# A change to a kernel

A Trainium2 kernel in raw Bass. Each change is traced through the code before it is run; then its result is given, and at the end why.

## The inputs

The reference program's inputs, by name, type and shape:

~~~text
x: float32 [1, 128, 128]
ctx_1024: float32 [1, 2048, 128]
mask_Bx1x1xS2_if1: int32 [1, 1, 1, 2048]
L0_xattn_w_sim: float32 [384]
L0_xattn_b_sim: float32 [1]
L0_xattn_W_qv: float32 [512, 128]
L0_xattn_b_qv: float32 [128]
L0_attn_Wq: float32 [128, 128]
L0_attn_bq: float32 [128]
L0_attn_Wk: float32 [128, 128]
L0_attn_bk: float32 [128]
L0_attn_Wv: float32 [128, 128]
L0_attn_bv: float32 [128]
L0_attn_Wo: float32 [128, 128]
L0_attn_bo: float32 [128]
L0_ffn_q_w: float32 [128, 128]
L0_ffn_q_b: float32 [128]
L0_ffn_k_w: float32 [128, 64]
L0_ffn_k_b: float32 [64]
L0_ffn_v_w: float32 [128, 64]
L0_ffn_v_b: float32 [64]
L0_ffn_o_w: float32 [128, 128]
L0_ffn_o_b: float32 [128]
L0_ffn_router_w: float32 [128, 8]
L0_ffn_router_b: float32 [8]
L0_ffn_w1: float32 [8, 128, 256]
L0_ffn_b1: float32 [8, 256]
L0_ffn_w2: float32 [8, 256, 128]
L0_ffn_b2: float32 [8, 128]
L1_xattn_Wq: float32 [128, 128]
L1_xattn_bq: float32 [128]
L1_xattn_Wk: float32 [128, 128]
L1_xattn_bk: float32 [128]
L1_xattn_Wv: float32 [128, 128]
L1_xattn_bv: float32 [128]
L1_xattn_Wo: float32 [128, 128]
L1_xattn_bo: float32 [128]
L1_attn_qkv_weight: float32 [384, 128]
L1_attn_proj_weight: float32 [128, 128]
L1_attn_proj_bias: float32 [128]
L1_ffn_q_nw: float32 [255, 128]
L1_ffn_q_nb: float32 [255]
L1_ffn_q_w1: float32 [256, 128, 16]
L1_ffn_q_b1: float32 [256, 16]
L1_ffn_q_w2: float32 [256, 16, 128]
L1_ffn_q_b2: float32 [256, 128]
L1_ffn_k_nw: float32 [255, 128]
L1_ffn_k_nb: float32 [255]
L1_ffn_k_w1: float32 [256, 128, 16]
L1_ffn_k_b1: float32 [256, 16]
L1_ffn_k_w2: float32 [256, 16, 128]
L1_ffn_k_b2: float32 [256, 128]
L1_ffn_v_nw: float32 [255, 128]
L1_ffn_v_nb: float32 [255]
L1_ffn_v_w1: float32 [256, 128, 16]
L1_ffn_v_b1: float32 [256, 16]
L1_ffn_v_w2: float32 [256, 16, 128]
L1_ffn_v_b2: float32 [256, 128]
L1_ffn_f_nw: float32 [255, 128]
L1_ffn_f_nb: float32 [255]
L1_ffn_f_w1: float32 [256, 128, 16]
L1_ffn_f_b1: float32 [256, 16]
L1_ffn_f_w2: float32 [256, 16, 128]
L1_ffn_f_b2: float32 [256, 128]
L2_xattn_W_q: float32 [128, 128]
L2_xattn_W_k: float32 [128, 128]
L2_xattn_W_v: float32 [128, 128]
L2_xattn_W_o: float32 [128, 128]
L2_xattn_b_o: float32 [128]
L2_attn_Wqkv: float32 [384, 128]
L2_attn_Wout: float32 [128, 128]
L2_attn_Wpos: float32 [16, 4]
L2_attn_coeffs: float32 [4, 101]
L2_ffn_ln1_scale: float32 [128]
L2_ffn_ln1_bias: float32 [128]
L2_ffn_w_qkv: float32 [128, 384]
L2_ffn_b_qkv: float32 [384]
L2_ffn_w_attnproj: float32 [128, 128]
L2_ffn_b_attnproj: float32 [128]
L2_ffn_ln2_scale: float32 [128]
L2_ffn_ln2_bias: float32 [128]
L2_ffn_w_gate: float32 [128, 8]
L2_ffn_b_gate: float32 [8]
L2_ffn_w_fc: float32 [8, 128, 512]
L2_ffn_b_fc: float32 [8, 512]
L2_ffn_w_fcproj: float32 [8, 512, 128]
L2_ffn_b_fcproj: float32 [8, 128]
L3_xattn_w_kv: float32 [128, 2048]
L3_xattn_w_q: float32 [128, 1024]
L3_xattn_w_out1: float32 [1024, 128]
L3_xattn_w_out2: float32 [128, 128]
L3_xattn_gamma: float32 [128]
L3_attn_Wq: float32 [128, 128]
L3_attn_Wk: float32 [128, 128]
L3_attn_Wv: float32 [128, 128]
L3_attn_Wm1: float32 [32, 128]
L3_attn_bm1: float32 [32]
L3_attn_Wm2: float32 [16, 32]
L3_attn_bm2: float32 [16]
L3_attn_Wproj: float32 [128, 128]
L3_attn_Wfc: float32 [512, 128]
L3_attn_Wcp: float32 [128, 512]
L3_ffn_conf_w: float32 [8, 128]
L3_ffn_conf_b: float32 [8]
L3_ffn_gate_w: float32 [8, 512, 128]
L3_ffn_up_w: float32 [8, 512, 128]
L3_ffn_down_w: float32 [8, 128, 512]
L3_ffn_wealth: float32 [8]
~~~

## The kernel

This version passes the check below. Parts that the changes do not touch are left out, as marked.

~~~python
from contextlib import ExitStack
import numpy as np
import concourse.bass as bass
from concourse import mybir
F32 = mybir.dt.float32
BF16 = mybir.dt.bfloat16
F32R = mybir.dt.float32r
I32 = mybir.dt.int32
ALU = mybir.AluOpType
ACT = mybir.ActivationFunctionType
AX = mybir.AxisListType
P = 128
CTX = 2048
KT_N = CTX // P
BANK = 512
NB = CTX // BANK
H = 16
E = 8
# ... lines 19 to 36 left out
LEAD = 14
# ... lines 38 to 44 stand in the diff
         ("hm4", H), ("bm8", P), ("bm4", P), ("before", E * E), ("gather", 15 * 16),
         ("flip", P), ("hm32", 4), ("hm32m", 4), ("strip", 2 * P - 8),
# ... lines 47 to 60 left out
W_B = [("l2x_q", 4 * P), ("l2x_k", P), ("l2x_v", P), ("l2x_o", P), ("l2a_qkv", 3 * P), ("l2a_o", P),
       ("l2f_qkv", 3 * P), ("l2f_p", P), ("l2f_g", E), ("l3x_q", 8 * P), ("l3x_k", 8 * P), ("l3x_v", 8 * P),
       ("l3x_o1", 8 * P), ("l3x_o2", P)]
W_C = [("q", P), ("k", P), ("v", P), ("m1", 32), ("m2", H), ("p", P), ("fc", 4 * P), ("cp", 4 * P), ("conf", E)]
# ... lines 65 to 69 left out
STAGES = ("l0x", "l0a", "l0f", "l1x", "l1a", "l1f", "l2x", "l2a", "l2f", "l3x", "l3a", "l3f")
def width(pack):
    return sum(n for _, n in pack)
class Steps:
    def __init__(self, sem):
        self.sem, self.order, self.value, self.taken = sem, [], {}, 0
    def plan(self, *names):
        for n in names:
            assert n not in self.value, n
            self.order.append(n)
            self.value[n] = len(self.order)
    def at(self, name):
        return self.value[name]
    def now(self, name):
        assert self.order[self.taken] == name, (self.order[self.taken], name)
        self.taken += 1
        return 1
def build(nc, dram, out, scratch):
    ctx = ExitStack()
    with ctx:
# ... lines 90 to 93 left out
        ps = ctx.enter_context(nc.psum_tensor("banks", [P, 8, BANK], F32))
        tiles = {n: sb("p_" + n, [P, width(PACKS[n])]) for n in ("first", "const", "cols", "w_a")}
        rows_t = sb("p_rows", [P, width(ROWS)])
        REG = 8192
        region_at = -(-nc.sbuf_base // 32) * 32
        region = sb("region", [P, 3 * REG])
# ... lines 100 to 105 left out
        probs = sb("probs", [P, 2, CTX])
        probsT_at = -(-nc.sbuf_base // 32) * 32
        probsT = sb("probsT", [P, 4, BANK])
        xs = sb("xs", [P, 2, P])
        xb = sb("xb", [P, P])
        xn = sb("xn", [P, P])
        xnT = sb("xnT", [P, P])
        tA = sb("tA", [P, P])
        tB = sb("tB", [P, P])
# ... lines 115 to 124 left out
        identb = sb("identb", [P, P], BF16)
        spread_bias = sb("spread_bias", [P, 4, 4])
# ... lines 127 to 134 left out
        causalb = sb("causalb", [P, P], BF16)
# ... lines 136 to 142 left out
        nmax = sb("nmax", [P, H])
# ... lines 144 to 158 left out
        at = {}
        for n, pack in (*((n, PACKS[n]) for n in tiles), ("rows", ROWS)):
            base = rows_t if n == "rows" else tiles[n]
# ... lines 162 to 174 left out
        leaves = {n: (region[:, o:o + LEAF1], region[:, o + LEAF1:o + LEAF]) for n, o in (("q", 0), ("v", LEAF), ("f", 0))}
        leaves["k"] = (spare[:, 0:LEAF1], values_t[:, 0:LEAF - LEAF1])
        w_b_at = 2 * REG - width(W_B) - width(W_C)
        assert w_b_at >= max(2 * LEAF, REG)
# ... lines 179 to 184 stand in the diff
        sbq = sb("sbq", [P, CTX])
        def over(name, shape, offset):
            return nc.alloc_sbuf_tensor_at(name, shape, F32R, offset=offset)
        keys_r = {"l1x": over("keys_l1x", [P, 4, CTX], region_at + 4 * REG),
# ... lines 189 to 191 left out
        query_lo = over("query_lo", [P, CTX], region_at + 8 * REG)
        ctx_hi = over("ctx_hi", [P, CTX], region_at + 8 * REG + 4 * CTX)
        ctx_lo = over("ctx_lo", [P, CTX], region_at + 8 * REG + 8 * CTX)
        rows_hi = over("rows_hi", [P, CTX], probsT_at)
# ... lines 196 to 202 stand in the diff
        PS, PU, PV, PX = (Steps(sem(n)) for n in ("peak_scores", "turned_scores", "weighed_units", "turned_shifts"))
        VM, VL, VQ, VO = (Steps(sem(n)) for n in ("peaks_found", "quad_peaks", "shifts_placed", "quads_taken"))
        GX, AP_ = (Steps(sem(n)) for n in ("shifts_split", "units_weighted"))
        PD, AR, AN = (Steps(sem(n)) for n in ("halves_apart", "rises_made", "queries_off"))
# ... lines 207 to 215 left out
        def vl(dve, ins):
            linked["v"] += 1
            ins.then_inc(v_link, 1)
            dve.wait_ge(v_link, linked["v"])
# ... lines 220 to 233 left out
        def mm(o, lhsT, rhs, start=True, stop=True):
            return nc.tensor.matmul(o, lhsT, rhs, start=start, stop=stop)
        def tr(o, i, n=P):
            return nc.tensor.transpose(o, i, ident[0:n, 0:n])
        def bc(ap, axis, shape):
            return ap.unsqueeze(axis).broadcast_to(shape)
        x_at = {n: i % 2 for i, n in enumerate(STAGES)}
# ... lines 241 to 254 left out
        def loaded(eng, name):
            eng.wait_ge(loads[name], {"node": 64, "keys_l1x": 15 * 16, "keys_l2x": 12 * 16}.get(name, 16))
# ... lines 257 to 292 left out
            sp.wait_ge(T.sem, T.at(("l3x", "pv", H // 2 - 1, 3)))
            load("w_l3f", region[:, 0:REG], dram["w_l3f"])
            sp.wait_ge(T.sem, T.at(("l3x", "w", H - 1)))
            load("w_l3d", region[:, 2 * REG:2 * REG + width(W_L3D)], dram["w_l3d"])
        def keep(n, bank):
            for _ in range(n):
                mm(ps[:, bank, 0:P], identb[:, :], identb[:, :])
# ... lines 300 to 314 left out
        def scaled_norm(dve, tag, src, scale, eps=EPS):
# ... lines 316 to 325 left out
        def turn_tensor(pe, tag, src, ready, bank=7, n=P):
            pe.wait_ge(V.sem, V.at(ready))
            tr(ps[0:n, bank, 0:P], src, P).then_inc(T.sem, T.now(tag + ".turned"))
        def turn_vector(dve, tag, dst, bank=7, n=P):
            dve.wait_ge(T.sem, T.at(tag + ".turned"))
            nc.vector.tensor_copy(dst[0:n, :], ps[0:n, bank, 0:P]).then_inc(V.sem, V.now(tag + ".T"))
# ... lines 332 to 355 left out
        def end_vector(dve, tag, src, base, ready):
            dve.wait_ge(T.sem, T.at(ready))
            nc.vector.tensor_tensor(xs[:, 1 - x_at[tag], :], src, base, ALU.add).then_inc(V.sem, V.now(tag + ".x"))
        RING = 5
        SCALAR_TURNS = 2
# ... lines 361 to 441 left out
        def ctx_vector(dve, tag, nh, scale, between=None):
# ... lines 443 to 458 left out
        def ctx_scalar(act, tag, nh, scale):
            for g in range(nh):
# ... lines 461 to 463 left out
                for b in QUARTERS:
                    nc.scalar.activation(probs[:, g % 2, b * BANK:(b + 1) * BANK], ring(g, b), ACT.Exp,
                                         bias=nmax[:, g:g + 1], scale=scale,
# ... lines 467 to 469 left out
        def sums_vector(dve, tag, nh, dst):
            dve.wait_ge(A.sem, A.at((tag, "x", nh - 1, NB - 1)))
            vl(dve, nc.vector.tensor_reduce(small3[:, 0:nh], wsum[:, :, 0:nh].rearrange("p b h -> p h b"), AX.X, ALU.add))
            return nc.vector.reciprocal(dst, small3[:, 0:nh])
        def self_plan(tag):
            T.plan(*((tag, "s", g) for g in range(4)))
            V.plan(*((tag, "sub", g) for g in range(4)))
# ... lines 477 to 491 stand in the diff
                rows = 64 if i < 2 else P
# ... lines 493 to 501 stand in the diff
                    if t == 3:
                        m.then_inc(T.sem, T.now((tag, "s", g)))
            keep(26, 7)
# ... lines 505 to 511 stand in the diff
            pe.wait_ge(V.sem, V.at(tag + ".v"))
# ... lines 513 to 520 left out
            for bank, const, name in ((5, "places", ".sums"), (4, "place", ".fold")):
                for half in range(2):
                    steps = V if half else A
                    if bank == 5:
                        pe.wait_ge(steps.sem, steps.at((tag, "gathered", half)))
                    for i, g in enumerate((half, 2 + half)):
                        o = (2 * half + i) * P
                        m = mm(ps[:, bank, 0:P], at[const][:, 96 - 32 * g:224 - 32 * g], probs[:, 1, o:o + P],
# ... lines 529 to 583 stand in the diff
            w3 = small3[:, :].rearrange("p (a b) -> p a b", a=E)
            nc.vector.tensor_tensor(w3, other, mine, ALU.is_gt)
            vl(dve, nc.vector.tensor_tensor(v3, other, mine, ALU.is_ge))
            vl(dve, nc.vector.tensor_tensor(small2[:, :], small2[:, :], at["before"], ALU.mult))
            vl(dve, nc.vector.tensor_tensor(small2[:, :], small2[:, :], small3[:, :], ALU.max))
            vl(dve, nc.vector.tensor_reduce(small3[:, 0:E], v3, AX.X, ALU.add))
            vl(dve, nc.vector.tensor_scalar(mask, small3[:, 0:E], 1.5, None, ALU.is_lt))
# ... lines 591 to 633 left out
        def moe_scalar(act, tag, func, bias):
            for g in range(tag_groups[tag]):
# ... lines 636 to 642 left out
                else:
                    if g >= 2:
                        act.wait_ge(T.sem, T.at((tag, "o", g - 2)))
                    for j in range(4):
                        nc.scalar.activation(probs[:, 1, o + j * P:o + (j + 1) * P], ps[:, g % 2, j * P:(j + 1) * P],
                                             func, bias=bias[:, 4 * g + j:4 * g + j + 1]).then_inc(
# ... lines 649 to 688 left out
        ramped, steps = probs[0:4, 0, 0:64], probs[0:64, 0, 64:64 + H]
# ... lines 690 to 901 left out
                pe.wait_ge(G.sem, G.at("prelude"))
# ... lines 903 to 938 left out
                                        ALU.mult).then_inc(V.sem, V.now("mask"))
# ... lines 940 to 960 left out
        def l0f():
# ... lines 962 to 970 stand in the diff
# ... lines 971 to 978 left out
# ... lines 979 to 985 stand in the diff
                keep(10, 0)
# ... lines 987 to 993 stand in the diff
                mm(ps[:, 7, 0:P], tB[:, :], at["w_l0f_o"]).then_inc(T.sem, T.now("l0f.mla"))
                keep(6, 5)
                turn_tensor(pe, "l0f.mla", tC[:, :], "l0f.mla", 6)
# ... lines 997 to 1000 left out
                def turn_weights(pe):
                    pe.wait_ge(V.sem, V.at("l0f.comb"))
                    tr(ps[0:E, 6, 0:P], s[:, 48:56]).then_inc(T.sem, T.now("l0f.combT"))
# ... lines 1004 to 1009 left out
            def _(dve):
# ... lines 1011 to 1018 stand in the diff
                                        bc(spread_bias[:, 1, :], 2, [P, 4, P]), ALU.add).then_inc(V.sem, V.now("l0f.k"))
                dve.wait_ge(T.sem, T.at("l0f.v"))
                va = vaug[:, 0:H * 9].rearrange("p (h w) -> p h w", h=H)
# ... lines 1022 to 1053 stand in the diff
            def _(pool):
                norm_gpsimd(pool, tag)
                route_gpsimd(pool, tag)
# ... lines 1057 to 1070 stand in the diff
            nc.gpsimd.tensor_tensor(s[:, 0:8], euler[:, :], s[:, 0:8], ALU.pow).then_inc(G.sem, G.now(tag + ".rexp"))
        def mix_vector(dve, tag, comb, experts, src, group):
            for e in experts:
                dve.wait_ge(T.sem, T.at((tag, "o", group(e))))
                last = e == E - 1
                dst = xs[:, 1 - x_at[tag], :] if last else (tE, tF)[e % 2][:, :]
                m = nc.vector.scalar_tensor_tensor(dst, expert(tag, e), comb[:, e:e + 1], src, ALU.mult, ALU.add)
                if last:
                    m.then_inc(V.sem, V.now(tag + ".x"))
                else:
                    vl(dve, m)
                src = dst
            return src
        def keys_tensor(pe, tag, wk, b, bank):
            mm(ps[:, bank, :], wk, ctxT[:, b * BANK:(b + 1) * BANK]).then_inc(T.sem, T.now((tag, "kp", b)))
# ... lines 1086 to 1119 left out
            act.wait_ge(T.sem, T.at(("l2x", "kp", b)))
            c = slice(b * BANK, (b + 1) * BANK)
            nc.scalar.copy(wide_high[:, c].bitcast(F32R), ps[:, KEY_BANKS[b], :])
            nc.scalar.copy(keysT[:, c], ps[:, KEY_BANKS[b], :]).then_inc(A.sem, A.now(("l2x", "k", b)))
        def low_gpsimd(pool, b):
            pool.wait_ge(A.sem, A.at(("l2x", "k", b)))
            c = slice(b * BANK, (b + 1) * BANK)
            nc.gpsimd.tensor_tensor(keysT[:, c], keysT[:, c], wide_high[:, c], ALU.subtract).then_inc(
                G.sem, G.now(("l2x", "low", b)))
# ... lines 1129 to 1136 left out
        def cross(tag, before, w, scale, masked, q_bias, v_bias, o_bias, pack):
# ... lines 1138 to 1162 left out
            for steps in (PU, PV, AP_):
                steps.plan(*((tag, u) for u in range(QUADS * UNITS)))
            T.plan(tag + ".sums", tag + ".o")
            V.plan(tag + ".o")
# ... lines 1167 to 1172 stand in the diff
            heads = at["hm32m"]
# ... lines 1174 to 1186 left out
            def spread(engine, t):
# ... lines 1188 to 1190 left out
            def _(pe):
# ... lines 1192 to 1273 left out
                        pe.wait_ge(A.sem, A.at(("l2x", "k", 0)))
# ... lines 1275 to 1288 left out
                        pe.wait_ge(A.sem, A.at(("l2x", "k", 1)))
                    keys_tensor(pe, "l2x", w_k2[:, :], b, KEY_BANKS[b])
# ... lines 1291 to 1326 left out
                for half in range(2):
# ... lines 1328 to 1331 left out
                    for u in range(last - 2 * RUN + 4 * half, last - 2 * RUN + 4 * half + 4):
# ... lines 1333 to 1346 stand in the diff
                start_vector(dve, tag, o_bias)
                for i, group in enumerate(groups):
# ... lines 1349 to 1361 left out
                def peak(h, a):
# ... lines 1363 to 1371 left out
                    else:
                        nc.vector.tensor_reduce(peaks[:, h // 4 % 2, i:i + 1], ps[:, 2 * a:2 * a + 2, :], AX.XY, ALU.max,
                                                negate=True).then_inc(VM.sem, VM.now((tag, h, a)))
# ... lines 1375 to 1409 left out
                vl(dve, nc.vector.reciprocal(tC[:, :], ps[:, 1, 0:P]))
# ... lines 1411 to 1417 stand in the diff
                if first:
                    loaded(act, "const")
                    al(act, nc.scalar.activation(heads_off[:, :], heads, ACT.Copy, scale=-1.0))
# ... lines 1421 to 1430 left out
                if first:
                    act.wait_ge(V.sem, V.at((tag, "lowq", 0)))
                    act.wait_ge(G.sem, G.at(tag + ".row4"))
                    for h in range(4):
                        nc.scalar.activation(query_off[:, h * P:(h + 1) * P], hi[:, 0:P], ACT.Copy,
                                             scale=heads_off[:, h:h + 1]).then_inc(AN.sem, AN.now((tag, h)))
# ... lines 1437 to 1451 left out
                for u in range(last):
# ... lines 1453 to 1455 left out
                    nc.scalar.activation(weighed[:, u % HELD * BANK:(u % HELD + 1) * BANK], ps[:, score_bank(u), :], ACT.Exp,
                                         scale=seen[:, 0:1] if masked else scale).then_inc(AP_.sem, AP_.now((tag, u)))
# ... lines 1458 to 1640 left out
        def tree_chain(dve, n, base, between=None):
# ... lines 1642 to 1743 left out
        def l1f():
# ... lines 1745 to 1749 left out
            V.plan("l1f.xh")
# ... lines 1751 to 1756 stand in the diff
            A.plan("l1f.k")
# ... lines 1758 to 1778 left out
            def _(pe):
                pe.wait_ge(G.sem, G.at("prelude"))
# ... lines 1781 to 1791 left out
                leaves_tensor(pe, 0, 1, 3, "l1f.leafq")
# ... lines 1793 to 1799 stand in the diff
                mm(ps[:, 0, 0:P], tC[:, :], tD[:, :]).then_inc(T.sem, T.now("l1f.s"))
# ... lines 1801 to 1803 left out
                tr(ps[:, 7, 0:P], tF[:, :]).then_inc(T.sem, T.now("l1f.p.turned"))
# ... lines 1805 to 1813 left out
                values_tensor(pe, "l2x", at["w_b.l2x_v"], (2, 3, 4, 5), (0,))
                pe.wait_ge(V.sem, V.at("l1f.turnf"))
                leaves_tensor(pe, 3, 1, 0, "l1f.leaff")
                values_tensor(pe, "l2x", at["w_b.l2x_v"], (2, 3, 4, 5), (1, 2, 3))
                for i in range(2):
                    if i:
                        pe.wait_ge(A.sem, A.at(("l2x", "v", 0)))
# ... lines 1821 to 1823 left out
                pe.wait_ge(A.sem, A.at(("l2x", "v", 3)))
# ... lines 1825 to 1833 left out
            def _(dve):
# ... lines 1835 to 1886 left out
                nc.vector.tensor_tensor(sbq[:, CHAIN * P:SCALED["f"] * P].rearrange("p (j n) -> p j n", n=P),
                                        bc(ident, 1, [P, drawn, P]),
                                        bc(units("f")[:, CHAIN:SCALED["f"]], 2, [P, drawn, P]), ALU.mult).then_inc(
                                            V.sem, V.now(("d", "f")))
                loaded(dve, "leaf2_f")
                vl(dve, nc.vector.tensor_tensor(xb[:, :], xb[:, :], tree_bias("f"), ALU.add))
                tree_chain(dve, "f", xb[:, :])
# ... lines 1894 to 1899 stand in the diff
                tree_scalar(act, "k", 8, LW)
                act.wait_ge(T.sem, T.at(("o", "k")))
                nc.scalar.copy(tD[:, :], ps[:, 5, 0:P]).then_inc(A.sem, A.now("l1f.k"))
# ... lines 1903 to 1908 left out
                for i in range(2):
                    act.wait_ge(T.sem, T.at(("l3x.wq", i)))
                    nc.scalar.copy(wide_queries(i), ps[:, 1 + i, :]).then_inc(A.sem, A.now(("l3x.wq", i)))
# ... lines 1912 to 1917 left out
            def _(pool):
# ... lines 1919 to 1936 left out
                nc.gpsimd.tensor_tensor(unit_rows("v", CHAIN), unit_rows("v", CHAIN), unit_rows("v", CHAIN + 1),
                                        ALU.add).then_inc(G.sem, G.now("l1f.sum"))
# ... lines 1939 to 1941 left out
# ... lines 1942 to 1970 stand in the diff
            @on("dve")
            def _(dve):
                dve.wait_ge(V.sem, V.at("l2x.x"))
                start_vector(dve, tag, None)
                dve.wait_ge(T.sem, T.at("l2a.k"))
                nc.vector.tensor_copy(kT4, ps[:, 5, :].rearrange("p (t n) -> p t n", n=P)).then_inc(V.sem, V.now("l2a.k"))
                dve.wait_ge(T.sem, T.at("l2a.v"))
# ... lines 1978 to 1989 stand in the diff
                pool.wait_ge(V.sem, V.at("l2a.xn"))
                gl(pool, nc.gpsimd.tensor_copy(ctx_hi[:, :], ctxT[:, :]))
                nc.gpsimd.tensor_tensor(ctx_lo[:, :], ctxT[:, :], ctx_hi[:, :].bitcast(F32),
# ... lines 1993 to 2007 stand in the diff
# ... lines 2008 to 2019 left out
# ... lines 2020 to 2040 stand in the diff
                pe.wait_ge(V.sem, V.at("l2f.o"))
                mm(ps[:, 7, 0:P], tB[:, :], at["w_b.l2f_p"]).then_inc(T.sem, T.now("l2f.ap"))
# ... lines 2043 to 2048 left out
                mm(ps[:, 7, 0:E], xnT[:, :], at["w_b.l2f_g"]).then_inc(T.sem, T.now("l2f.route"))
                loaded(pe, "w_l2f")
                def rank(pe):
                    pe.wait_ge(V.sem, V.at("l2f.mask"))
# ... lines 2053 to 2065 left out
            def _(dve):
                dve.wait_ge(V.sem, V.at("l2a.x"))
# ... lines 2068 to 2073 left out
                vl(dve, nc.vector.scalar_tensor_tensor(xn[:, :], x, mv[:, 0:1], at["ln1_s"], ALU.subtract, ALU.mult))
                dve.wait_ge(G.sem, G.at("l2f.rstd"))
                nc.vector.scalar_tensor_tensor(tA[:, :], xn[:, :], roots[:, 1:2], at["ln1_b"], ALU.mult,
# ... lines 2077 to 2083 stand in the diff
                dve.wait_ge(T.sem, T.at("l2f.v"))
                va = vaug[:, 0:H * 9].rearrange("p (h w) -> p h w", h=H)
# ... lines 2086 to 2092 stand in the diff
                scaled_norm(dve, "l2f2", tG[:, :], at["ln2_s"])
                nc.vector.tensor_tensor(xb[:, :], xs[:, x_at[tag], :], tG[:, :], ALU.add)
                dve.wait_ge(G.sem, G.at("l2f2.rstd"))
                nc.vector.scalar_tensor_tensor(tB[:, :], xn[:, :], mv[:, 3:4], at["ln2_b"], ALU.mult,
# ... lines 2097 to 2104 stand in the diff
                for e in range(E):
# ... lines 2106 to 2108 left out
                for e in range(E):
                    dve.wait_ge(T.sem, T.at((tag, "o", (3, 3, 3, 3, 5, 5, 6, 7)[e])))
                    nc.vector.tensor_tensor(probs[:, 0, e * P:(e + 1) * P], expert(tag, e), b2rows[:, e * P:(e + 1) * P],
                                            ALU.add).then_inc(V.sem, V.now(("l2f.eo", e)))
# ... lines 2113 to 2125 stand in the diff
            def _(pool):
# ... lines 2127 to 2132 left out
                pool.wait_ge(V.sem, V.at("l2f.mask"))
                gl(pool, nc.gpsimd.tensor_copy(rows_hi[:, :], values_t[:, 0:CTX]))
                pool.wait_ge(V.sem, V.at(("l2f.perm", E - 1)))
                nc.gpsimd.tensor_tensor(rows_lo[:, :], values_t[:, 0:CTX], rows_hi[:, :].bitcast(F32),
                                        ALU.subtract).then_inc(G.sem, G.now("l3x.rows"))
# ... lines 2138 to 2648 left out
                def group(e):
                    return (3, 3, 3, 3, 5, 5, 6, 7)[e]
# ... lines 2651 to 2669 left out
        biases = shared[:, :]
        dists = sb("dists", [H, 255])
        qT4 = probs[:, 0, 0:BANK].rearrange("p (t n) -> p t n", n=P)
# ... lines 2673 to 2733 left out
    c["before"] = np.tile((e[None, :] < e[:, None]).reshape(1, E * E), (P, 1))
# ... lines 2735 to 2830 left out
~~~

## The check

Each version is built for the chip and then run in the instruction-level simulator with its race detector on. The run must end, and the outputs must be finite and agree with the reference within bounds. A version can fail by a data race, a semaphore race, a deadlock, NaN or inf, wrong values, a read of memory that it has not written, or a refusal by the build. The simulator fills memory that was never written with NaN and refuses most reads of bytes that still belong to an earlier tile. The race detector takes semaphore waits and drains, with what follows from them, as order. Queue order serves between TensorE's matmuls and transposes, except in the row-tile case below; on another engine it does not order a compute instruction's write after an earlier compute instruction's read, whatever the distance. It also counts as data races, when nothing orders them, two engines on one PSUM bank and 32-partition quadrant, reads included; two matmuls from different row tiles of one tiling mode into one bank and quadrant; and two Pool instructions in which different Q7 cores both read or both write the same 16 partitions, the cores being counted from each operand's start partition. A wait on an engine's compute instruction covers its earlier compute instructions. Most reads of SBUF or PSUM bytes last written under another tensor's name are refused, padding included.

## Change 1, to the kernel above

~~~diff
--- before.py
+++ after.py
@@ -38,7 +38,8 @@
 HELD = 16
 RUN = 8
 VALUE_BANKS = (6, 7, 4, 7)
-TURNED = (4, 5, 0, 1)
+TURNED = (4, 5, 0, (1, 2))
+QUERY_BANKS = (4, 7)
 KEY_BANKS = (4, 5, 6, 5)
 FIRST = [("ident", P)]
 CONST = [("causal", P), ("cos", P), ("sin", P), ("tri", P), ("iota1", P), ("hm8", H),
@@ -179,6 +180,7 @@
         inside(2 * REG, "w_l0f")
         inside(0, "w_l2f")
         inside(inside(w_b_at, "w_b"), "w_c")
+        vo_at = w_b_at + sum(w for n, w in W_B[:[n for n, _ in W_B].index("l3x_v")])
         inside(0, "w_l3f")
         inside(2 * REG, "w_l3d")
         sbq_at = -(-nc.sbuf_base // 32) * 32
@@ -196,7 +198,7 @@
         rows_lo = over("rows_lo", [P, CTX], values_at)
         weights_hi = over("weights_hi", [P, KT_N, 2, P], region_at)
         weights_lo = over("weights_lo", [P, KT_N, 2, P], region_at + 4 * 2 * CTX)
-        w_vo = region[:, 2 * REG + 3 * CTX:3 * REG]
+        w_vo = region[:, vo_at:vo_at + 2 * CTX // 2]
         b2rows = sbq[:, 8 * P:]
         ident = at["ident"]
         T, V, A, G = (Steps(sem(n)) for n in ("tensor_steps", "vector_steps", "scalar_steps", "gpsimd_steps"))
@@ -477,15 +479,18 @@
             A.plan(*((tag, "exp", g) for g in range(4)))
             T.plan(*((tag, "t", g) for g in range(4)), (tag, "U", 0), (tag, "U", 1), tag + ".sums", tag + ".fold")
             V.plan((tag, "e", 0), (tag, "e", 2), (tag, "e", 3), (tag, "gathered", 1), tag + ".o")
-            A.plan((tag, "e", 1), (tag, "gathered", 0))
+            A.plan((tag, "e", 1), (tag, "e", 3), (tag, "gathered", 0))
         def taken(eng, tag, g):
-            steps = A if g == 1 else V
-            eng.wait_ge(steps.sem, steps.at((tag, "e", g)))
+            for steps in {1: (A,), 3: (V, A)}.get(g, (V,)):
+                eng.wait_ge(steps.sem, steps.at((tag, "e", g)))
         def heads_tensor(pe, tag, base, q, k, wv):
-            for bank, o in ((4, q), (5, k)):
-                for t in range(4):
-                    m = mm(ps[:, bank, t * P:(t + 1) * P], base[:, o + 8 * t:o + 8 * t + P], xnT[:, :])
-                m.then_inc(T.sem, T.now(tag + (".q" if bank == 4 else ".k")))
+            for t in range(4):
+                m = mm(ps[:, 5, t * P:(t + 1) * P], base[:, k + 8 * t:k + 8 * t + P], xnT[:, :])
+            m.then_inc(T.sem, T.now(tag + ".k"))
+            for t in range(4):
+                m = mm(ps[:, QUERY_BANKS[t // 2], t * P:(t + 1) * P], base[:, q + 8 * t:q + 8 * t + P], xnT[:, :])
+                if t % 2:
+                    m.then_inc(T.sem, T.now((tag, "q", t // 2)))
             mm(ps[:, 6, 0:P], xnT[:, :], wv).then_inc(T.sem, T.now(tag + ".v"))
         def biases_tensor(bank):
             for i in range(4):
@@ -493,9 +498,10 @@
                 m = mm(ps[:, bank, 4 * i:4 * i + 4], (pick4 if i < 2 else pick8)[0:rows, :], own_bias[0:rows, i, :])
             m.then_inc(T.sem, T.now("biases"))
         def self_tensor(pe, tag, first=None):
-            pe.wait_ge(A.sem, A.at(tag + ".q"))
             pe.wait_ge(V.sem, V.at(tag + ".k"))
             for t in range(4):
+                if t % 2 == 0:
+                    pe.wait_ge(A.sem, A.at((tag, "q", t // 2)))
                 for g in range(4):
                     r = slice(32 * g, 32 * g + 8)
                     m = mm(ps[:, g, t * P:(t + 1) * P], qT4[r, t, :], kT4[r, t, :], first is None, first is None or t == 3)
@@ -505,7 +511,8 @@
             for g in range(4):
                 pe.wait_ge(A.sem, A.at((tag, "exp", g)))
                 for j in range(4):
-                    m = tr(ps[:, TURNED[g], j * P:(j + 1) * P], probs[:, 1, (4 * g + j) * P:(4 * g + j + 1) * P])
+                    bank = TURNED[3][j // 2] if g == 3 else TURNED[g]
+                    m = tr(ps[:, bank, j * P:(j + 1) * P], probs[:, 1, (4 * g + j) * P:(4 * g + j + 1) * P])
                 m.then_inc(T.sem, T.now((tag, "t", g)))
                 if g < 3:
                     keep((6, 6, 10)[g], 7)
@@ -529,55 +536,59 @@
                                half == i == 0, half == i == 1)
                 m.then_inc(T.sem, T.now(tag + name))
             keep(10, 2)
-        def self_vector(dve, tag, scale):
+        def self_vector(dve, tag):
             for g in range(4):
                 dve.wait_ge(T.sem, T.at((tag, "s", g)))
                 s = ps[:, g, :].rearrange("p (h t) -> p h t", h=4)
                 m4 = nmax[:, 4 * g:4 * g + 4]
+                m = nc.vector.tensor_reduce(m4, s, AX.X, ALU.max, negate=True)
                 if g % 2:
-                    vl(dve, nc.vector.tensor_reduce(m4, s, AX.X, ALU.max))
-                    nc.vector.tensor_scalar(m4, m4, -scale, None, ALU.mult).then_inc(V.sem, V.now((tag, "sub", g)))
-                    continue
-                vl(dve, nc.vector.tensor_reduce(m4, s, AX.X, ALU.max))
-                nc.vector.tensor_tensor(probs[:, 1, g * BANK:(g + 1) * BANK].rearrange("p (h t) -> p h t", h=4), s,
-                                        bc(nmax[:, 4 * g:4 * g + 4], 2, [P, 4, P]),
-                                        ALU.subtract).then_inc(V.sem, V.now((tag, "sub", g)))
-            for g in (0, 2, 3):
+                    vl(dve, m)
+                    m = nc.vector.tensor_tensor(probs[:, 1, g * BANK:(g + 1) * BANK].rearrange("p (h t) -> p h t", h=4), s,
+                                                bc(m4, 2, [P, 4, P]), ALU.add)
+                m.then_inc(V.sem, V.now((tag, "sub", g)))
+            for g in (0, 2):
                 dve.wait_ge(T.sem, T.at((tag, "t", g)))
                 nc.vector.tensor_copy(probsT[:, g, :], ps[:, TURNED[g], :]).then_inc(V.sem, V.now((tag, "e", g)))
+            dve.wait_ge(T.sem, T.at((tag, "t", 3)))
+            nc.vector.tensor_copy(probsT[:, 3, 0:2 * P], ps[:, TURNED[3][0], 0:2 * P]).then_inc(V.sem, V.now((tag, "e", 3)))
             dve.wait_ge(T.sem, T.at((tag, "U", 1)))
             nc.vector.tensor_copy(probs[:, 1, 2 * P:4 * P], ps[:, 7, 0:2 * P]).then_inc(V.sem, V.now((tag, "gathered", 1)))
             dve.wait_ge(T.sem, T.at(tag + ".sums"))
             vl(dve, nc.vector.reciprocal(tA[:, :], ps[:, 5, 0:P]))
             dve.wait_ge(T.sem, T.at(tag + ".fold"))
             nc.vector.tensor_tensor(tB[:, :], ps[:, 4, 0:P], tA[:, :], ALU.mult).then_inc(V.sem, V.now(tag + ".o"))
-        def self_scalar(act, tag, scale):
+        def self_scalar(act, tag):
             for g in range(4):
                 act.wait_ge(V.sem, V.at((tag, "sub", g)))
-                p = probs[:, 1, g * BANK:(g + 1) * BANK]
                 if g % 2:
+                    p = probs[:, 1, g * BANK:(g + 1) * BANK]
+                    m = nc.scalar.activation(p, p, ACT.Exp)
+                else:
                     for j in range(4):
                         h = 4 * g + j
                         m = nc.scalar.activation(probs[:, 1, h * P:(h + 1) * P], ps[:, g, j * P:(j + 1) * P], ACT.Exp,
-                                                 scale=scale, bias=nmax[:, h:h + 1])
-                else:
-                    m = nc.scalar.activation(p, p, ACT.Exp, scale=scale)
+                                                 bias=nmax[:, h:h + 1])
                 m.then_inc(A.sem, A.now((tag, "exp", g)))
             act.wait_ge(T.sem, T.at((tag, "t", 1)))
             nc.scalar.copy(probsT[:, 1, :], ps[:, TURNED[1], :]).then_inc(A.sem, A.now((tag, "e", 1)))
+            act.wait_ge(T.sem, T.at((tag, "t", 3)))
+            nc.scalar.copy(probsT[:, 3, 2 * P:4 * P], ps[:, TURNED[3][1], 2 * P:4 * P]).then_inc(A.sem, A.now((tag, "e", 3)))
             act.wait_ge(T.sem, T.at((tag, "U", 0)))
             nc.scalar.copy(probs[:, 1, 0:2 * P], ps[:, 6, 0:2 * P]).then_inc(A.sem, A.now((tag, "gathered", 0)))
         def queries_scalar(act, tag, which, scale=1.0):
-            act.wait_ge(T.sem, T.at(tag + ".q"))
-            if which is None:
-                nc.scalar.activation(probs[:, 0, 0:BANK], ps[:, 4, :], ACT.Copy, scale=scale).then_inc(
-                    A.sem, A.now(tag + ".q"))
-                return
-            act.wait_ge(V.sem, V.at("biases"))
-            for t in range(4):
-                m = nc.scalar.activation(qT4[:, t, :], ps[:, 4, t * P:(t + 1) * P], ACT.Identity,
-                                         bias=spread_bias[:, which, t:t + 1])
-            m.then_inc(A.sem, A.now(tag + ".q"))
+            if which is not None:
+                act.wait_ge(V.sem, V.at("biases"))
+            for i in range(2):
+                act.wait_ge(T.sem, T.at((tag, "q", i)))
+                if which is None:
+                    m = nc.scalar.activation(probs[:, 0, 2 * i * P:2 * (i + 1) * P],
+                                             ps[:, QUERY_BANKS[i], 2 * i * P:2 * (i + 1) * P], ACT.Copy, scale=scale)
+                else:
+                    for t in range(2 * i, 2 * i + 2):
+                        m = nc.scalar.activation(qT4[:, t, :], ps[:, QUERY_BANKS[i], t * P:(t + 1) * P], ACT.Identity,
+                                                 bias=spread_bias[:, which, t:t + 1], scale=scale)
+                m.then_inc(A.sem, A.now((tag, "q", i)))
         def top2(dve, vals, mask):
             mine, other = bc(vals, 2, [P, E, E]), bc(vals, 1, [P, E, E])
             v3 = small2[:, :].rearrange("p (a b) -> p a b", a=E)
@@ -962,9 +973,9 @@
             tag = "l0f"
             T.plan("biases")
             start_plan(tag)
-            T.plan("l0f.q", "l0f.k", "l0f.v")
+            T.plan("l0f.k", ("l0f", "q", 0), ("l0f", "q", 1), "l0f.v")
             V.plan("biases", "l0f.k", "l0f.v")
-            A.plan("l0f.q")
+            A.plan(("l0f", "q", 0), ("l0f", "q", 1))
             self_plan(tag)
             T.plan("l0f.mla")
             V.plan("l0f.mla")
@@ -979,7 +990,7 @@
             @on("pe")
             def _(pe):
                 pe.wait_ge(G.sem, G.at("wide"))
-                biases_tensor(5)
+                biases_tensor(1)
                 pe.wait_ge(G.sem, G.at("prelude"))
                 keep(14, 0)
                 pe.wait_ge(V.sem, V.at("l0f.var"))
@@ -987,7 +998,6 @@
                 start_tensor(pe, tag)
                 keep(6, 0)
                 pe.wait_ge(V.sem, V.at("l0f.xn.T"))
-                pe.wait_ge(V.sem, V.at("biases"))
                 heads_tensor(pe, tag, sbq, 0, WIDE, at["w_l0f_v"])
                 self_tensor(pe, tag)
                 pe.wait_ge(V.sem, V.at("l0f.o"))
@@ -1011,8 +1021,10 @@
                 dve.wait_ge(V.sem, V.at("l0a.x"))
                 start_vector(dve, tag, None)
                 dve.wait_ge(T.sem, T.at("biases"))
-                nc.vector.tensor_copy(spread_bias[:, :, :].rearrange("p a b -> p (a b)"), ps[:, 5, 0:16]).then_inc(
-                    V.sem, V.now("biases"))
+                spread = ps[:, 1, 0:16].rearrange("p (a b) -> p a b", b=4)
+                nc.vector.tensor_scalar(spread_bias[:, 0, :], spread[:, 0, :], 0.5, None, ALU.mult)
+                nc.vector.tensor_scalar(spread_bias[:, 2, :], spread[:, 2, :], float(8 ** -0.5), None, ALU.mult)
+                nc.vector.tensor_copy(spread_bias[:, 1::2, :], spread[:, 1::2, :]).then_inc(V.sem, V.now("biases"))
                 dve.wait_ge(T.sem, T.at("l0f.k"))
                 dve.wait_ge(V.sem, V.at("biases"))
                 nc.vector.tensor_tensor(kT4, ps[:, 5, :].rearrange("p (t n) -> p t n", n=P),
@@ -1022,32 +1034,34 @@
                 nc.vector.tensor_tensor(va[:, :, 0:8], ps[:, 6, 0:P].rearrange("p (h w) -> p h w", h=H),
                                         at["l0f_vb"].rearrange("p (h w) -> p h w", h=H), ALU.add).then_inc(
                                             V.sem, V.now("l0f.v"))
-                self_vector(dve, tag, 0.5)
+                self_vector(dve, tag)
                 dve.wait_ge(T.sem, T.at("l0f.mla"))
                 nc.vector.tensor_tensor(tC[:, :], ps[:, 7, 0:P], at["l0f_ob"], ALU.add).then_inc(V.sem, V.now("l0f.mla"))
                 turn_vector(dve, "l0f.mla", tD, 6)
                 route_vector(dve, "l0f", at["l0f_rb"])
-                top2(dve, s[:, 16:24], s[:, 24:32])
-                vl(dve, nc.vector.tensor_tensor_reduce(s[:, 32:40], s[:, 16:24], s[:, 24:32], 1.0, 0.0, ALU.mult,
+                vl(dve, nc.vector.tensor_tensor(xb[:, :], xs[:, x_at[tag], :], xn[:, :], ALU.add))
+                dve.wait_ge(G.sem, G.at("l0f.rexp"))
+                nc.vector.tensor_reduce(s[:, 9:10], s[:, 0:8], AX.X, ALU.add)
+                vl(dve, nc.vector.tensor_tensor_reduce(s[:, 32:40], s[:, 0:8], s[:, 24:32], 1.0, 0.0, ALU.mult,
                                                        ALU.add, s[:, 40:41]))
-                vl(dve, nc.vector.tensor_scalar(s[:, 41:42], s[:, 40:41], 1e-8, None, ALU.add))
+                vl(dve, nc.vector.scalar_tensor_tensor(s[:, 41:42], s[:, 9:10], 1e-8, s[:, 40:41], ALU.mult, ALU.add))
                 vl(dve, nc.vector.reciprocal(s[:, 42:43], s[:, 41:42]))
                 nc.vector.tensor_scalar(s[:, 48:56], s[:, 32:40], s[:, 42:43], 0.3, ALU.mult,
                                         ALU.mult).then_inc(V.sem, V.now("l0f.comb"))
-                vl(dve, nc.vector.tensor_tensor(xb[:, :], xs[:, x_at[tag], :], xn[:, :], ALU.add))
                 dve.wait_ge(V.sem, V.at("l0f.comb"))
+                def group(e):
+                    return 1 if e < 4 else e // 2
+                m = mix_vector(dve, tag, s[:, 48:56], range(4), xb[:, :], group)
                 dve.wait_ge(T.sem, T.at("l0f.combT"))
                 nc.vector.tensor_copy(tG[0:E, :], ps[0:E, 6, 0:P]).then_inc(V.sem, V.now("l0f.combT"))
-                def group(e):
-                    return 1 if e < 4 else e // 2
-                m = mix_vector(dve, tag, s[:, 48:56], range(5), xb[:, :], group)
+                m = mix_vector(dve, tag, s[:, 48:56], range(4, 6), m, group)
                 dve.wait_ge(T.sem, T.at("l0f.b2"))
                 vl(dve, nc.vector.tensor_tensor(xb[:, :], m, ps[:, 7, 0:P], ALU.add))
-                mix_vector(dve, tag, s[:, 48:56], range(5, E), xb[:, :], group)
+                mix_vector(dve, tag, s[:, 48:56], range(6, E), xb[:, :], group)
             @on("act")
             def _(act):
-                queries_scalar(act, tag, 0)
-                self_scalar(act, tag, 0.5)
+                queries_scalar(act, tag, 0, 0.5)
+                self_scalar(act, tag)
                 table(0, ACT.Gelu)
                 moe_scalar(act, tag, ACT.Gelu, at["l0f_b1"])
             @on("pool")
@@ -1057,14 +1071,11 @@
         def route_vector(dve, tag, bias):
             s = small4
             dve.wait_ge(T.sem, T.at(tag + ".route"))
-            vl(dve, nc.vector.tensor_tensor(s[:, 0:8], ps[:, 7, 0:E], bias, ALU.add))
-            vl(dve, nc.vector.tensor_reduce(s[:, 8:9], s[:, 0:8], AX.X, ALU.max))
-            nc.vector.tensor_scalar(s[:, 0:8], s[:, 0:8], s[:, 8:9], None, ALU.subtract).then_inc(
+            vl(dve, nc.vector.tensor_tensor(s[:, 56:64], ps[:, 7, 0:E], bias, ALU.add))
+            vl(dve, nc.vector.tensor_reduce(s[:, 8:9], s[:, 56:64], AX.X, ALU.max))
+            nc.vector.tensor_scalar(s[:, 0:8], s[:, 56:64], s[:, 8:9], None, ALU.subtract).then_inc(
                 V.sem, V.now(tag + ".rmax"))
-            dve.wait_ge(G.sem, G.at(tag + ".rexp"))
-            vl(dve, nc.vector.tensor_reduce(s[:, 9:10], s[:, 0:8], AX.X, ALU.add))
-            vl(dve, nc.vector.reciprocal(s[:, 10:11], s[:, 9:10]))
-            vl(dve, nc.vector.tensor_scalar(s[:, 16:24], s[:, 0:8], s[:, 10:11], None, ALU.mult))
+            top2(dve, s[:, 56:64], s[:, 24:32])
         def route_gpsimd(pool, tag):
             s = small4
             pool.wait_ge(V.sem, V.at(tag + ".rmax"))
@@ -1167,6 +1178,7 @@
             T.plan(tag + ".y")
             V.plan(tag + ".x")
             keys = keys_r[tag]
+            product_bank = 3 if masked else 4
             home = shared if masked else keysT
             hi = home[:, 3 * BANK:]
             groups = ((0,), (1, 2, 3))
@@ -1333,14 +1345,22 @@
                         weigh(u)
                 for u in range(last - RUN, last):
                     weigh(u)
+                if not masked:
+                    loaded(pe, "bias")
+                    bias(2)
                 fold(QUADS - 1).then_inc(T.sem, T.now(tag + ".o"))
                 if v_bias is not None:
                     pe.wait_ge(A.sem, A.at(tag + ".vb"))
                     mm(ps[:, 3, 0:P], tG[:, :], w("o"), True, False)
-                keep(18 if v_bias is None else 14, 6)
+                if masked:
+                    keep(14, 6)
+                else:
+                    bias(3)
+                    keep(4, 6)
                 pe.wait_ge(V.sem, V.at(tag + ".o"))
-                mm(ps[:, 3, 0:P], tB[:, :], w("o"), v_bias is None, True).then_inc(T.sem, T.now(tag + ".y"))
-                keep(4, 6)
+                mm(ps[:, product_bank, 0:P], tB[:, :], w("o"), v_bias is None, True).then_inc(T.sem, T.now(tag + ".y"))
+                if masked:
+                    keep(4, 6)
             @on("dve")
             def _(dve):
                 dve.wait_ge(V.sem, V.at(before))
@@ -1411,7 +1431,7 @@
                 dve.wait_ge(T.sem, T.at(tag + ".o"))
                 m = nc.vector.tensor_tensor(tB[:, :], ps[:, 0, 0:P], tC[:, :], ALU.mult)
                 m.then_inc(V.sem, V.now(tag + ".o"))
-                end_vector(dve, tag, ps[:, 3, 0:P], xb[:, :], tag + ".y")
+                end_vector(dve, tag, ps[:, product_bank, 0:P], xb[:, :], tag + ".y")
             @on("act")
             def _(act):
                 table(3 if masked else 4, ACT.Exp)
@@ -1751,6 +1771,8 @@
             turn_plan("l1f.xh")
             T.plan("l1f.nodeq", "l1f.nodes", "l1f.leafq", "l1f.leaves")
             V.plan("l1f.turnq", "l1f.pathq.even", "l1f.pathq", "l1f.turns", "l1f.paths.even", "l1f.paths")
+            T.plan("l3x.vo")
+            A.plan("l3x.vo")
             tree_plan("q")
             A.plan("l1f.q")
             tree_plan("k")
@@ -1793,7 +1815,15 @@
                 keep(8, 0)
                 pe.wait_ge(V.sem, V.at("l1f.turns"))
                 leaves_tensor(pe, 1, 2, 1, "l1f.leaves")
+                loaded(pe, "w_b")
+                for h in range(H):
+                    r = 64 * (h % 2)
+                    c = h // 2
+                    m = mm(ps[:, 4 + 2 * (h % 2) + c // 4, (c % 4) * P:(c % 4 + 1) * P],
+                           at["w_b.l3x_v"][r:r + 64, c * P:(c + 1) * P], at["w_b.l3x_o1"][r:r + 64, c * P:(c + 1) * P])
+                m.then_inc(T.sem, T.now("l3x.vo"))
                 keep(8, 0)
+                pe.wait_ge(A.sem, A.at("l3x.vo"))
                 tree_tensor(pe, "q")
                 tree_tensor(pe, "k")
                 pe.wait_ge(A.sem, A.at("l1f.k"))
@@ -1894,6 +1924,11 @@
                 end_vector(dve, tag, ps[:, 7, 0:P], xb[:, :], ("o", "f"))
             @on("act")
             def _(act):
+                act.wait_ge(T.sem, T.at("l3x.vo"))
+                w4 = w_vo.rearrange("p (c s n) -> p c s n", s=2, n=P)
+                for i in range(2):
+                    m = nc.scalar.copy(w4[:, :, i, :], ps[:, 4 + 2 * i:6 + 2 * i, :].rearrange("p a (b n) -> p (a b) n", n=P))
+                m.then_inc(A.sem, A.now("l3x.vo"))
                 tree_scalar(act, "q", 8, LW)
                 act.wait_ge(T.sem, T.at(("o", "q")))
                 nc.scalar.copy(tC[:, :], ps[:, 4, 0:P]).then_inc(A.sem, A.now("l1f.q"))
@@ -1942,29 +1977,26 @@
                 pool.wait_ge(T.sem, T.at(("o", "k")))
                 nc.gpsimd.memset(values_t[:, 0:KT_N * VW].rearrange("p (u w) -> p u w", w=PW)[:, :, 16:18],
                                  1.0).then_inc(G.sem, G.now("l2x.ones"))
+        def bias(g):
+            mm(ps[:, g, :], at["flip"], biases[:, g * BANK:(g + 1) * BANK], True, False)
         def l2a():
             tag = "l2a"
             start_plan(tag)
-            T.plan("l2a.q", "l2a.k", "l2a.v")
+            T.plan("l2a.k", ("l2a", "q", 0), ("l2a", "q", 1), "l2a.v")
             V.plan("l2a.k", "l2a.v")
-            A.plan("l2a.q")
+            A.plan(("l2a", "q", 0), ("l2a", "q", 1))
             G.plan("l3x.split")
             self_plan(tag)
             T.plan("l2a.y")
             V.plan("l2a.x")
             @on("pe")
             def _(pe):
-                loaded(pe, "bias")
-                def bias(g):
-                    mm(ps[:, g, :], at["flip"], biases[:, g * BANK:(g + 1) * BANK], True, False)
                 bias(0)
                 bias(1)
                 start_tensor(pe, tag)
                 pe.wait_ge(V.sem, V.at("l2a.xn.T"))
                 w = at["w_b.l2a_qkv"]
                 heads_tensor(pe, tag, w, 0, P, w[:, 2 * P:3 * P])
-                bias(2)
-                bias(3)
                 self_tensor(pe, tag, True)
                 pe.wait_ge(V.sem, V.at("l2a.o"))
                 mm(ps[:, 7, 0:P], tB[:, :], at["w_b.l2a_o"]).then_inc(T.sem, T.now("l2a.y"))
@@ -1978,12 +2010,12 @@
                 va = vaug[:, 0:H * 9].rearrange("p (h w) -> p h w", h=H)
                 nc.vector.tensor_copy(va[:, :, 0:8], ps[:, 6, 0:P].rearrange("p (h w) -> p h w", h=H)).then_inc(
                     V.sem, V.now("l2a.v"))
-                self_vector(dve, tag, 1.0)
+                self_vector(dve, tag)
                 end_vector(dve, tag, ps[:, 7, 0:P], xs[:, x_at[tag], :], "l2a.y")
             @on("act")
             def _(act):
                 queries_scalar(act, tag, None, float(8 ** -0.5))
-                self_scalar(act, tag, 1.0)
+                self_scalar(act, tag)
             @on("pool")
             def _(pool):
                 norm_gpsimd(pool, tag)
@@ -1993,15 +2025,13 @@
                                         ALU.subtract).then_inc(G.sem, G.now("l3x.split"))
         def l2f():
             tag = "l2f"
-            T.plan("l3x.vo")
-            A.plan("l3x.vo")
             V.plan("l2f.var")
             G.plan("l2f.rstd")
             V.plan("l2f1.h")
             turn_plan("l2f1.h")
-            T.plan("l2f.q", "l2f.k", "l2f.v")
+            T.plan("l2f.k", ("l2f", "q", 0), ("l2f", "q", 1), "l2f.v")
             V.plan("l2f.k", "l2f.v")
-            A.plan("l2f.q")
+            A.plan(("l2f", "q", 0), ("l2f", "q", 1))
             self_plan(tag)
             T.plan("l2f.ap")
             V.plan("l2f.x1")
@@ -2020,21 +2050,13 @@
             s = small4
             @on("pe")
             def _(pe):
-                pe.wait_ge(G.sem, G.at("prelude"))
+                for g in range(4):
+                    mm(ps[:, g, :], identb[:, :], bc(causalb[:, :], 1, [P, 4, P]), True, False)
                 pe.wait_ge(V.sem, V.at("l2a.x"))
-                for h in range(H):
-                    r = 64 * (h % 2)
-                    c = h // 2
-                    m = mm(ps[:, 4 + 2 * (h % 2) + c // 4, (c % 4) * P:(c % 4 + 1) * P],
-                           at["w_b.l3x_v"][r:r + 64, c * P:(c + 1) * P], at["w_b.l3x_o1"][r:r + 64, c * P:(c + 1) * P])
-                m.then_inc(T.sem, T.now("l3x.vo"))
-                keep(16, 0)
-                for g in range(3):
-                    mm(ps[:, g, :], identb[:, :], bc(causalb[:, :], 1, [P, 4, P]), True, False)
-                turn_tensor(pe, "l2f1.h", tA[:, :], "l2f1.h", 3)
+                keep(8, 7)
+                turn_tensor(pe, "l2f1.h", tA[:, :], "l2f1.h", 6)
+                keep(4, 7)
                 pe.wait_ge(V.sem, V.at("l2f1.h.T"))
-                mm(ps[:, 3, :], identb[:, :], bc(causalb[:, :], 1, [P, 4, P]), True, False)
-                pe.wait_ge(A.sem, A.at("l3x.vo"))
                 w = at["w_b.l2f_qkv"]
                 heads_tensor(pe, tag, w, 0, P, w[:, 2 * P:3 * P])
                 self_tensor(pe, tag, True)
@@ -2077,7 +2099,7 @@
                                                ALU.add).then_inc(V.sem, V.now("l2f1.h"))
                 vl(dve, nc.vector.tensor_scalar(tE[:, :], x, mv[:, 0:1], roots[:, 0:1], ALU.subtract, ALU.mult))
                 nc.vector.tensor_tensor(xb[:, :], tE[:, :], at["l2f_ap"], ALU.add)
-                turn_vector(dve, "l2f1.h", xnT, 3)
+                turn_vector(dve, "l2f1.h", xnT, 6)
                 dve.wait_ge(T.sem, T.at("l2f.k"))
                 nc.vector.tensor_tensor(kT4, ps[:, 5, :].rearrange("p (t n) -> p t n", n=P),
                                         bc(spread_bias[:, 3, :], 2, [P, 4, P]), ALU.add).then_inc(V.sem, V.now("l2f.k"))
@@ -2086,7 +2108,7 @@
                 nc.vector.tensor_tensor(va[:, :, 0:8], ps[:, 6, 0:P].rearrange("p (h w) -> p h w", h=H),
                                         at["l2f_bv"].rearrange("p (h w) -> p h w", h=H), ALU.add).then_inc(
                                             V.sem, V.now("l2f.v"))
-                self_vector(dve, tag, float(8 ** -0.5))
+                self_vector(dve, tag)
                 dve.wait_ge(T.sem, T.at("l2f.ap"))
                 nc.vector.tensor_tensor(tG[:, :], ps[:, 7, 0:P], xb[:, :], ALU.add).then_inc(V.sem, V.now("l2f.x1"))
                 dve.wait_ge(V.sem, V.at("l2f.x1"))
@@ -2097,8 +2119,11 @@
                                                ALU.add).then_inc(V.sem, V.now("l2f2.h"))
                 turn_vector(dve, "l2f2.h", xnT, 6)
                 route_vector(dve, "l2f", at["l2f_gb"])
-                top2(dve, s[:, 16:24], s[:, 24:32])
-                nc.vector.tensor_tensor(s[:, 32:40], s[:, 16:24], s[:, 24:32], ALU.mult).then_inc(V.sem, V.now("l2f.mask"))
+                dve.wait_ge(G.sem, G.at("l2f.rexp"))
+                vl(dve, nc.vector.tensor_reduce(s[:, 9:10], s[:, 0:8], AX.X, ALU.add))
+                vl(dve, nc.vector.reciprocal(s[:, 10:11], s[:, 9:10]))
+                nc.vector.scalar_tensor_tensor(s[:, 32:40], s[:, 0:8], s[:, 10:11], s[:, 24:32], ALU.mult,
+                                               ALU.mult).then_inc(V.sem, V.now("l2f.mask"))
                 dve.wait_ge(T.sem, T.at("l2f.rank"))
                 vl(dve, nc.vector.tensor_copy(s[:, 40:48], ps[:, 7, 0:E]))
                 loaded(dve, "l2f_b2")
@@ -2113,13 +2138,8 @@
                 end_vector(dve, tag, ps[:, 6, 0:P], xb[:, :], "l2f.y")
             @on("act")
             def _(act):
-                act.wait_ge(T.sem, T.at("l3x.vo"))
-                w4 = w_vo.rearrange("p (c s n) -> p c s n", s=2, n=P)
-                for i in range(2):
-                    m = nc.scalar.copy(w4[:, :, i, :], ps[:, 4 + 2 * i:6 + 2 * i, :].rearrange("p a (b n) -> p (a b) n", n=P))
-                m.then_inc(A.sem, A.now("l3x.vo"))
-                queries_scalar(act, tag, 2)
-                self_scalar(act, tag, float(8 ** -0.5))
+                queries_scalar(act, tag, 2, float(8 ** -0.5))
+                self_scalar(act, tag)
                 table(1, ACT.Gelu_apprx_tanh)
                 moe_scalar(act, tag, ACT.Gelu_apprx_tanh, at["l2f_bfc"])
             @on("pool")
~~~

### Trace

1. Inventory, in diff order.
- `TURNED[3]` becomes banks (1, 2); `QUERY_BANKS = (4, 7)` is new.
- `w_vo` moves inside `w_b` at `vo_at`.
- `self_plan` gains A step `(tag,"e",3)`; `taken` waits on V and A for g=3.
- `heads_tensor` issues k first (bank 5), then q halves in banks 4 and 7.
- `biases_tensor` moves to bank 1.
- `self_tensor` waits per q half.
- `self_vector`/`self_scalar` swap odd and even groups, negate in the reduce, and drop the scale.
- `queries_scalar` works in halves with a scale.
- l0f gets scaled `spread_bias`, gating on logits, and a reordered mix.
- `route_vector` puts logits in `s[:,56:64]`.
- `cross` puts the l2x product in bank 4 and issues `bias(2)`, `bias(3)`.
- l1f gains the `l3x.vo` products; l2f loses them and writes its masks earlier; its turn uses bank 6.

2. Does `w_vo` hit live bytes? W_B before `l3x_v` is 15P + 8 + 16P = 3976 columns. W_B totals 48P+8 = 6152 and W_C 12P+56 = 1592, so `w_b_at` = 16384-7744 = 8640 and `vo_at` = 12616. The width 2048 ends at 14664, exactly covering `l3x_v` and `l3x_o1`; `l3x_o2` starts there. ACT overwrites them only after `act.wait_ge(T.sem, T.at("l3x.vo"))`, the last product. `keys_l1x` spans columns 8192 to 16384, but its stage precedes l1f. Both names are slices of `region`, so no foreign-name read arises. The placement of `keys_l2x` is left out; later printed code still reads `w_b` in l2x and l2a, so that span has to survive there.

3. The vo products in l1f. For h=0: rows 0-63, bank 4, columns 0:P. h=1: rows 64-127, bank 6. h=8: c=4, bank 6-2=4+0+1=5. h=15: bank 7, columns 3P:4P. Even and odd row tiles never share a bank. ACT copies banks 4-5 and 6-7 and increments A; PE has `pe.wait_ge(A.sem, A.at("l3x.vo"))` before `tree_tensor(pe, "q")`. T order is leaves, vo, tree q, and the A plan also puts vo first. Whether DVE still reads banks 4-7 from the node products lies in omitted lines; PE has waited for `l1f.turns`. The `w_b` load's own trigger is also left out.

4. Step order in the self stages. T executes k, (q,0), (q,1), v, as planned in all three stages. A executes (q,0), (q,1), exp 0..3, e1, e3, gathered 0, matching `self_plan`. V executes sub 0..3, e0, e2, e3, gathered 1, o, and the plan agrees. No builder assertion is visible here.

5. Is bank 7 safe for q's second half? The DVE copy of xnT was waited for by `.xn.T` in l0f and l2a. In l2f the turn uses bank 6, and bank 7's earlier `l2a.y` reader is covered by `pe.wait_ge(V.sem, V.at("l2a.x"))` before `keep(8, 7)`. ACT's read of bank 7 is awaited at t=2, before `keep(26, 7)`.

6. Scores and softmax. t=0,1 need (q,0); t=2,3 need (q,1). DVE stores -max. For g=0 ACT computes exp(s + nmax) directly from bank 0; for g=1 DVE writes s + (-max) after `vl`, and ACT exponentiates in place. The scale sits in q: 0.5(q)+0.5b in l0f, and rows 2 and 0 of `spread_bias` are prescaled, rows 1 and 3 are not. l2a already scaled q. In l2f the causal mask is now added unscaled, a stronger mask than before. Values agree.

7. Turned group 3. j=0,1 go to bank 1, j=2,3 to bank 2. Bank 1 was read by DVE, bank 2 by DVE and then ACT exp 2. PE waits for exp 3, and ACT waited for sub 3, so both are finished. DVE copies bank 1 columns 0:2P, ACT bank 2 columns 2P:4P: complete coverage. `keep(10, 2)` follows the wait for gathered 0, later than ACT's e3. The U matmuls in lines 513 to 520 are left out; a keep in bank 2 there would matter, and none can be seen.

8. Removed PE wait on V `biases`. DVE reads bank 1 for three operations before incrementing `biases`. Scores first overwrite bank 1 after the wait on `l0f.k`, which is a later V step. `start_tensor` and the three keeps leave bank 1 alone in the printed lines. The three DVE writes cover disjoint rows, and the wait on the last covers the others. Bias into bank 5 no longer collides with k.

9. l0f gating. Top-2 of logits picks the same experts as top-2 of probabilities. GpSimd rewrites `s[:,0:8]` while DVE touches 56:64 and 24:32, so bytes stay disjoint. The weight e·m/(Σem + 1e-8·Σe) equals the old ratio. The reduce into column 9 precedes a `vl` on the next op, which covers it. `small4` needs 64 columns; its declaration is left out. In l2f, column 10 is awaited before the fused product.

10. Mix reorder. e=0..3 wait for ("o",1) and only then is `combT` copied. If PE waited for V `combT` before producing ("o",1), this would hang. That code is left out. The old DVE order consumed group 2 before `l0f.b2`, which fits b2 being late. Destinations run tE, tF, tE, tF, then tE, tF, and `xb` takes tF; then tE and xs. Correct.

11. l2x tail. `bias(2)` opens bank 2 before the last fold, `bias(3)` opens bank 3 after it. Banks 2 and 3 can be score banks too, with ACT's exp as the last reader before; the weigh code that waits for it is omitted. Bank 4 is either idle or a score bank, and its exps precede the last `weigh`. DVE reads y from bank 4, and l2a's q reaches bank 4 only after `l2a.xn.T`, a later V step. Bias groups in 2 and 3 see no other start=True write before scores, since heads use 4 to 7. `loaded(pe, "bias")` moved earlier; its load trigger is left out, and a trigger past the last fold would deadlock. `bias` is a build-level function, and the stages need the later `biases`, so it is defined when used.

12. l2f masks now precede the wait for `l2a.x`. Readers of banks 0-3 in l2a finished before `l2a.o`, which PE awaited. The dropped `prelude` wait was already made by PE in l0f and l1f, so `causalb` is ordered.

13. Weighing. No printed line yields a fault. Among the open places are the bias load trigger, banks 2 and 3 at the l2x tail, and PE's position for b2. The riskiest new access is ACT's write of `w_vo` over its own source weights, closed by the wait on `l3x.vo`. The forecast is a pass, with deadlock or a bank race as the residual risks.

Verdict before the run: it passes the check (chance of passing: 77 in 100).

### Result

The version passed the check. It also gave the right result on a Trainium2 chip.

## Why change 1 passed

A near version failed with a data race:

~~~text
PsumBankConflict: PSUM bank conflict (core 0): DVE READ(banks) and the earlier PE WRITE(banks) both use PSUM bank 0, partitions 0-31, and nothing orders them: the earlier instruction is PE instruction #1509 and engine DVE is only synchronized with PE instructions through #1508.
Prior Instruction I-2091 :  PE Matmult wait:S[loaded_bias]>=16 out=[dt.float32@banks_set:[[4096, 128], [1, 512]]] in=[dt.float32@shared_set:[[2048, 128], [1, 512]], dt.float32@p_const_set+1232:[[2639, 128], [1, 128]]] start_tensor_calc=True stop_tensor_calc=False tile_size=(128, 128) tile_position=(0, 0) 
[cut]
~~~

From that version to this one:

~~~diff
--- before.py
+++ after.py
@@ -1179,4 +1179,5 @@
             V.plan(tag + ".x")
             keys = keys_r[tag]
+            product_bank = 3 if masked else 4
             home = shared if masked else keysT
             hi = home[:, 3 * BANK:]
@@ -1345,4 +1346,7 @@
                 for u in range(last - RUN, last):
                     weigh(u)
+                if not masked:
+                    loaded(pe, "bias")
+                    bias(2)
                 fold(QUADS - 1).then_inc(T.sem, T.now(tag + ".o"))
                 if v_bias is not None:
@@ -1352,10 +1356,10 @@
                     keep(14, 6)
                 else:
-                    loaded(pe, "bias")
-                    for g in range(3):
-                        bias(g)
+                    bias(3)
+                    keep(4, 6)
                 pe.wait_ge(V.sem, V.at(tag + ".o"))
-                mm(ps[:, 3, 0:P], tB[:, :], w("o"), v_bias is None, True).then_inc(T.sem, T.now(tag + ".y"))
-                keep(4, 6)
+                mm(ps[:, product_bank, 0:P], tB[:, :], w("o"), v_bias is None, True).then_inc(T.sem, T.now(tag + ".y"))
+                if masked:
+                    keep(4, 6)
             @on("dve")
             def _(dve):
@@ -1428,5 +1432,5 @@
                 m = nc.vector.tensor_tensor(tB[:, :], ps[:, 0, 0:P], tC[:, :], ALU.mult)
                 m.then_inc(V.sem, V.now(tag + ".o"))
-                end_vector(dve, tag, ps[:, 3, 0:P], xb[:, :], tag + ".y")
+                end_vector(dve, tag, ps[:, product_bank, 0:P], xb[:, :], tag + ".y")
             @on("act")
             def _(act):
@@ -1988,6 +1992,6 @@
             @on("pe")
             def _(pe):
-                pe.wait_ge(V.sem, V.at("l2x.x"))
-                bias(3)
+                bias(0)
+                bias(1)
                 start_tensor(pe, tag)
                 pe.wait_ge(V.sem, V.at("l2a.xn.T"))
~~~

The easiest place to break is the end of l2x, where the bias preload for l2a is tucked into the tail. After `fold(QUADS - 1)`, DVE still reads bank 1 in the reciprocal's input and bank 0 in `nc.vector.tensor_tensor(tB[:, :], ps[:, 0, 0:P], ...)`. Ahead of the wait that covers those reads, the passing version issues only `bias(2)`, before that fold, and `bias(3)`, after it. `bias(0)` and `bias(1)` come in l2a, behind `pe.wait_ge(V.sem, V.at(tag + ".o"))`, which covers both reads.

The near version ran `for g in range(3): bias(g)` before that wait. The message's PE write waits on `loaded_bias`, takes `shared` as an operand and has `stop_tensor_calc=False`: that is `bias(0)`, #1509. DVE is ordered only through #1508, likely the fold. The DVE read is not printed; likely it is the multiply from bank 0. The message supplies the missing order; the PSUM page gives the same rule by bank and quadrant, and reports wrong data from such collisions on trn2. Here the write also lands on the data being read.

Since `bias(3)` now precedes the output product, a product in bank 3 with start set would destroy the bias; `product_bank` 4 avoids that, and `end_vector` reads the same bank. That variant was not run.

The trace in hindsight. The forecast was right. Step 11 came nearest: it placed `bias(2)`, `bias(3)` and the bank 4 product correctly. It never asked about DVE's reads of banks 0 and 1 after the fold, or named the `.o` wait that lets `bias(0)` and `bias(1)` follow in l2a. The final step instead ranked the `w_vo` overwrite as riskiest.

The sums of step 2 recount: 3976, 6152, 1592, 8640, 12616, 14664. Steps 2, 3, 7, 9, 10 and 11 left points to omitted lines: the placement of `keys_l2x`, load triggers, readers of banks 4 to 7, the U matmuls, the width of `small4`, the position of `combT` and the wait for the last reader of banks 2 and 3. The pass settles these for the checker.

To carry over. When matmuls for a later stage are moved into an earlier stage's tail, list for each target bank the last read on another engine, and check that the TensorE stream has waited for that read before the first new write.
